# A change to a kernel

A Trainium2 kernel in raw Bass. Each change is traced through the code before it is run; then its result is given, and at the end why.

## The inputs

From the reference program:

~~~python
kernel_name = 'mk_gnn_preln_d4_gnn_r32_b6d6f2'
~~~

The reference program's inputs, by name, type and shape:

~~~text
x: float32 [3125, 128]
src: int32 [53125]
dst: int32 [53125]
edge_weight: float32 [53125]
L0_gnn_W: float32 [128, 256]
L0_gnn_b: float32 [128]
L1_gnn_W1: float32 [257, 128]
L1_gnn_b1: float32 [128]
L1_gnn_W2: float32 [128, 128]
L1_gnn_b2: float32 [128]
L1_gnn_U1: float32 [256, 128]
L1_gnn_c1: float32 [128]
L1_gnn_U2: float32 [128, 128]
L1_gnn_c2: float32 [128]
L2_gnn_W_emb: float32 [128, 128]
L2_gnn_b_emb: float32 [128]
L2_gnn_W1: float32 [128, 256]
L2_gnn_att_src1: float32 [2, 128]
L2_gnn_att_dst1: float32 [2, 128]
L2_gnn_b1: float32 [256]
L2_gnn_W2: float32 [256, 128]
L2_gnn_att_src2: float32 [1, 128]
L2_gnn_att_dst2: float32 [1, 128]
L2_gnn_b2: float32 [128]
L3_gnn_Wl1: float32 [128, 128]
L3_gnn_bl1: float32 [128]
L3_gnn_Wr1: float32 [128, 128]
L3_gnn_Wl2: float32 [128, 128]
L3_gnn_bl2: float32 [128]
L3_gnn_Wr2: float32 [128, 128]
~~~

## The kernel

This version passes the check below. Parts that the changes do not touch are left out, as marked.

~~~python
from contextlib import ExitStack
import numpy as np
import concourse.bass as bass
from concourse import mybir
N, D, E = 3125, 128, 53125
P = 125
W = N // P
EDGES = 128
TILES = -(-E // EDGES)
STEPS = TILES + W - 1
SK, SJ = 110, 4
Q = 20
QW = -(-N // Q)
NP = QW * Q
CSTEPS = TILES + QW - 1
CK, CJ = 52, 11
GCN_ROUNDS, GCN_STEPS, CNT_PER_ROUND = 44, 10, 13
TABLES = 5
GE = TABLES * EDGES
MSG_ROUNDS, MSG_SLOTS, HALF = 55, 8, 4
SUM_BANKS = (1, 2, 3, 6)
MAX_PARTS = ((0, 1600), (1600, N))
POOL_SLOTS = (1,)
GROUP = 5
GROUPS = W // GROUP
GC = GROUP * P
KEEP = 12
BIG = 3.0e38
SLOPE = 0.2
FIXED = 4096.0
PARTS = (2, 3)
# ... lines 32 to 35 left out
ALU = mybir.AluOpType
ACT = mybir.ActivationFunctionType
AX = mybir.AxisListType
RMAX = bass.bass_isa.ReduceOp.max
STAGES = (("steps", SJ), ("counts", CJ),
# ... lines 41 to 48 left out
def before(stage):
    n = 0
    for name, rounds in STAGES:
        if name == stage:
            return n
        n += rounds
    raise KeyError(stage)
def after(stage):
    return before(stage) + dict(STAGES)[stage]
def gnn(nc, a, out):
    ctx = ExitStack()
    with ctx:
        def sb(name, shape, dt=f32):
            return ctx.enter_context(nc.sbuf_tensor(name, shape, dt))
        sems = {}
        def sig(name):
            if name not in sems:
                sems[name] = ctx.enter_context(nc.semaphore(name))
            return sems[name]
        def dram(name, shape, dt=f32):
            return nc.dram_tensor(name, shape, dt).ap()
# ... lines 70 to 78 left out
        def nodes(ap):
            return ap.rearrange("(w p) d -> p w d", p=P)
        K = sb("K", [128, W, NP], f16)
        U = sb("U", [128, 11100])
# ... lines 83 to 94 left out
        KA = K[:, KEEP:, :].rearrange("p b d -> p (b d)").bitcast(f32)
        def carve(arena, words):
            at = [0]
            def take(*shape, dt=f32):
                size = int(np.prod(shape))
                need = size if dt in (f32, i32) else -(-size // 2)
                assert at[0] + need <= words, (at[0], need, words)
                v = arena[:, at[0]:at[0] + need]
                at[0] += need
                if dt is not f32:
                    v = v.bitcast(dt)[:, 0:size]
                if len(shape) == 2:
                    v = v.rearrange("p (a b) -> p a b", a=shape[0])
                elif len(shape) == 3:
                    v = v.rearrange("p (a b c) -> p a b c", a=shape[0], b=shape[1])
                return v
            return take
        UWORDS, KWORDS = 11100, (W - KEEP) * NP // 2
        take = carve(U, UWORDS)
        SRC = take(STEPS, dt=i32)
        LAST = take(STEPS)
        IK, CIK = take(STEPS, dt=i32), take(CSTEPS, dt=i32)
        SRCF = take(STEPS)
        WT = take(STEPS)
        KEY, SLO = take(CSTEPS, dt=f16), take(CSTEPS, dt=f16)
        HN = take(W, D)
# ... lines 121 to 125 left out
        take = carve(U, UWORDS)
        take(3 * STEPS + CSTEPS)
        macc = take(W, D + 1)
        MG = take(MSG_SLOTS, D)
        lasthot = take(MSG_SLOTS, P)
        Qc = take(MSG_SLOTS, D)
        take = carve(wts[:, :, :].rearrange("p a b -> p (a b)"), 8 * D)
# ... lines 133 to 135 left out
        take = carve(rowv_all, 4 * W)
        take(2 * W)
        again, spare = take(TABLES), take(1)
        take = carve(KA, KWORDS)
        X, H, Y, T, HT, QU = (take(W * D) for _ in range(6))
# ... lines 141 to 143 left out
        penb = [Y[:, (4 + n) * 512:(5 + n) * 512] for n in range(2)]
        relu, scan = T[:, 0:512], T[:, 512:1024]
        back = T[:, 1024:1024 + HALF * (D + 1)].rearrange("p (s c) -> p s c", s=HALF)
        take = carve(KA, KWORDS)
        st_i = take(SJ, 4 * EDGES, dt=i32)
        st_w = take(SJ, EDGES)
        st_f = [take(SJ, EDGES) for _ in range(4)]
        ct_i = take(CJ, 2 * EDGES, dt=i32)
        ct_f = [take(CJ, EDGES) for _ in range(5)]
        ct_q = take(CJ, EDGES, dt=i32)
        tl_i = take(TILES, dt=i32)
        tl_f = [take(TILES) for _ in range(5)]
        tl_q = take(TILES, dt=i32)
        stp = take(SJ, 6)
        ctp = take(CJ, 6)
        stp_i, ctp_i = take(2, SJ, dt=i32), take(2, CJ, dt=i32)
        take = carve(U, UWORDS)
        xw = take(W, D + 1)
        cols = take(12, W)
        AB = [take(2, GC) for _ in range(2)]
        zs = take(GROUP, GC)
        yg = take(GROUP, D)
        att = take(2, D)
        take = carve(U, UWORDS)
        take(W * (D + 1) + 12 * W + 4 * GC)
        ATT_T = take(W * D)
        macc_att = ATT_T[:, 0:N]
        take = carve(U, UWORDS)
        V1, V2, V3 = take(W * (D + 1)), take(W * D), take(N)
        hs1 = U[:, 0:W * (2 * D + 2) // 2].bitcast(f16).rearrange("p (w c) -> p w c", w=W)
        hs2 = U[:, 0:W * (3 * D + 2) // 2].bitcast(bf16).rearrange("p (w c) -> p w c", w=W)
        S1, S2, H3 = U[:, 0:W * D], U[:, W * (D + 1):W * (2 * D + 1)], U[:, UWORDS - W * D:]
        agg1 = S2.rearrange("p (w d) -> p w d", w=W)
        agg2 = U[:, W * (3 * D + 2) // 2:][:, 0:(GROUP - 1) * GROUPS * D].rearrange("p (w d) -> p w d", d=D)
        rest = U[:, W * (3 * D + 2) // 2:][:, 0:13 * D].rearrange("p (w d) -> p w d", d=D)
        def mean_of(v, g, w):
            if v == 0:
                where = agg1, g * GROUP + w
            elif w < GROUP - 1:
                where = agg2, g * (GROUP - 1) + w
            else:
                where = bias, g
            return where[0][0:P, bass.ds(where[1], 1), :].rearrange("p a d -> p (a d)")
        PS = ctx.enter_context(nc.psum_tensor("PS", [128, 8, 512], f32))
        pairs_of_banks = [PS[:, n:n + 2, :].rearrange("p b (j c) -> p (b j) c", c=128) for n in (0, 6)]
        def mm_of(n):
            return pairs_of_banks[n % 2]
        KB = K[:, 0:KEEP, :].rearrange("p b d -> p (b d)").bitcast(f32)
        take = carve(KB, KEEP * NP // 2)
# ... lines 193 to 197 left out
        def wide(v):
            return v[0:P, 0:W * D].rearrange("p (w d) -> p w d", w=W)
        def over_features(v):
            return v.unsqueeze(2).to_broadcast([P, W, D])
        def over_windows(v):
            return v.unsqueeze(1).to_broadcast([P, W, D])
        @block.sync
        def _(sp):
            def loads(name, *pairs):
                for dst, src in pairs:
                    sp.dma_start(dst, src).then_inc(sig(name), 16)
            loads("x_in", (wide(X0), nodes(a["x"])))
            loads("sched_in", (tl_i[0:SK], a["last"].partition_broadcast(SK)),
# ... lines 211 to 230 left out
            def edge_rows(q, half):
                part = lambda v: v[bass.ds(q * TABLES, TABLES), :].rearrange("s e -> (s e)")
                sp.dma_start(dst_hot[half][0:P], part(dl_d).partition_broadcast(P)).then_inc(sig(f"edges_in{half}"), 16)
                sp.dma_start(src_row[half], part(src_d).partition_broadcast(128)).then_inc(sig(f"edges_in{half}"), 16)
            sp.wait_ge(sig("rows_out"), 64)
            for half in range(2):
# ... lines 237 to 243 left out
            def region(n):
                return slice(n * W * D, (n + 1) * W * D if n < 5 else KWORDS)
# ... lines 246 to 267 left out
            loads("qrow_in", (QU[P:P + 1].rearrange("p (w d) -> p w d", w=W),
                              a["L1_wrow"].unsqueeze(1).to_broadcast([1, W, D])))
            sp.wait_ge(sig("dense_copied"), after("msg_P"))
            loads("p_out", (nodes(p_d), wide(Y)))
            def message_rows(q, half):
                part = lambda v: v[bass.ds(q * HALF, HALF), :].rearrange("s e -> (s e)")
                sp.dma_start(dlb[half][0:P], part(dl_d).partition_broadcast(P)).then_inc(sig(f"rows_in{half}"), 16)
                sp.dma_start(mrhs[half][P:P + 1], part(w_d).unsqueeze(0)).then_inc(sig(f"rows_in{half}"), 16)
            def segment_rows(q, half):
                sp.dma_start(penb[half], pen_d[bass.ds(q * HALF, HALF), :].rearrange("s e -> (s e)")
                             .partition_broadcast(128)).then_inc(sig(f"pen_in{half}"), 16)
            sp.wait_ge(sig("p_out"), 16)
            for half in range(2):
                message_rows(half, half)
                segment_rows(half, half)
            with sp.Fori(1, MSG_ROUNDS) as r:
                for half in range(2):
                    sp.wait_ge(sig("pre_ready"), r * 2 + (half - 1))
                    message_rows(r * 2 + half, half)
                    sp.wait_ge(sig("scan_ready"), r * 2 + half)
                    segment_rows(r * 2 + half, half)
            sp.wait_ge(sig("msg_ready"), MSG_ROUNDS * 2 + 1)
            later = ["L2_emb", "L2_W1a", "L2_W1b", "L2_W2a", "L2_W2b"]
            loads("wts2_in", *[(wts[:, n, :], a[b]) for n, b in enumerate(later)])
            sp.wait_ge(sig("x2_made"), 1)
            loads("x_out", (nodes(x_d), wide(X)))
            for n, stage in ((5, "msg_out"), (4, "gat_emb"), (2, "gat_eT"), (0, None), (3, "gat_x1")):
                if stage:
                    sp.wait_ge(sig("dense_copied"), after(stage))
                else:
                    sp.wait_ge(sig("x_out"), 16)
                loads("k_in", (KA[0:P, region(n)], k_d[:, region(n)]))
            loads("xw_out", (nodes(xw1_d), wide(H)))
            sp.wait_ge(sig("xw_out"), 16)
            loads("k_in", (KA[0:P, region(1)], k_d[:, region(1)]))
            loads("wts3_in", *[(wts[:, 5 + n, :], a[b]) for n, b in enumerate(("L3_Wl1", "L3_Wr1", "L3_Wl2"))])
            def store_out(sp, u, g):
                sp.wait_ge(sig("outs_free"), u * GROUPS + g + 1)
                loads("o_out", (o_d[u][g * GC:(g + 1) * GC, :].rearrange("(w p) d -> p w d", p=P), yg[0:P]))
            for u in range(3):
                if u == 1:
                    sp.wait_ge(sig("outs_ready"), GROUPS * u)
                    loads("xw_in", (xw[0:P, :, 0:D], nodes(xw1_d)))
                if u:
                    sp.wait_ge(sig("outs_free"), GROUPS * u)
                loads("att_in", *[(att[0:P, n, :], a[b].partition_broadcast(P))
                                  for n, b in enumerate((f"L2_src{u}", f"L2_dst{u}"))])
                sp.wait_ge(sig("dense_copied"), after(f"rows{u}"))
                loads("rowsAB_out", (rows_d[u].rearrange("a (w p) -> (a w) p", p=P),
                                     yg[0:2 * W].rearrange("p a b -> p (a b)")[:, 0:P]))
                sp.wait_ge(sig("rowsAB_out"), 16 * (u + 1))
                for g in range(GROUPS):
                    if g > 1:
                        sp.wait_ge(sig("min_ready"), (u * GROUPS + g - 1) * W)
                    loads(f"ab_in{g % 2}", (AB[g % 2][0:P], rows_d[u][:, g * GC:(g + 1) * GC].unsqueeze(0).to_broadcast([P, 2, GC])))
                    if g > 1:
                        store_out(sp, u, g - 2)
                store_out(sp, u, GROUPS - 2)
                store_out(sp, u, GROUPS - 1)
                if u == 1:
                    sp.wait_ge(sig("o_out"), 16 * 2 * GROUPS)
                    loads("o_in", (wide(V1), nodes(o_d[0])))
                    sp.wait_ge(sig("dense_copied"), after("gat_o0T"))
                    loads("o_in", (wide(V1), nodes(o_d[1])))
            sp.wait_ge(sig("dense_copied"), after("gat_x2"))
            loads("wts4_in", (wts[:, 0, :], a["L3_Wr2"]))
            sp.wait_ge(sig("o_out"), 16 * 3 * GROUPS)
            loads("x3_in", (wide(S1), nodes(x_d)), (wide(H3), nodes(o_d[2])))
            sp.wait_ge(sig("x3_made"), 1)
# ... lines 337 to 345 left out
        def _(pool):
# ... lines 347 to 357 left out
            def gather(dst, rows, index, sem):
                pool.indirect_dma_start(dst, None, rows, bass.IndirectOffsetOnAxis(ap=index, axis=0)).then_inc(sem, 16)
# ... lines 360 to 389 left out
            for u in range(3):
                pool.wait_ge(sig("range_in"), u + 1)
                pool.partition_all_reduce(scal[0:P, 2:4], scal[0:P, 0:2], P, RMAX).then_inc(sig("range_out"), 1)
                for g in range(GROUPS):
                    with pool.Fori(0, GROUPS) as q:
                        for i in POOL_SLOTS:
                            pool.wait_ge(sig("exp_ready"), q * GROUP + (u * W * GROUPS + g * W + i + 1))
                            nc.gpsimd.tensor_tensor(zs[0:P, i, :], zs[0:P, i, :],
                                                    K[0:P, bass.ds(q * GROUP + i, 1), g * GC:(g + 1) * GC]
                                                    .rearrange("p a d -> p (a d)"), ALU.mult).then_inc(sig("pool_z_ready"), 1)
        @block.scalar
        def _(act):
            def copy_round(n, pairs, func=ACT.Copy, **kw):
                act.wait_ge(sig("dense_ready"), n + 1)
                for dst, src in pairs:
                    ins = nc.scalar.activation(dst, src(mm_of(n)), func, **kw)
                ins.then_inc(sig("dense_copied"), 1)
            def turned(stage, dst):
                for g in range(GROUPS):
                    copy_round(before(stage) + g,
                               [(dst[:, g * GC:(g + 1) * GC].rearrange("p (w n) -> p w n", w=GROUP), lambda mm: mm[:, 0:GROUP, 0:P])])
            def straight(stage, dst):
                for g in range(GROUPS):
                    copy_round(before(stage) + g, [(dst[0:P, g * GROUP:(g + 1) * GROUP, 0:D], lambda mm: mm[0:P, 0:GROUP, :])])
            def roots(n):
                act.wait_ge(sig("root_in"), n)
                nc.scalar.activation(rowv[:, 1, :], rowv[:, 1, :], ACT.Sqrt).then_inc(sig("root_out"), 1)
            roots(1)
# ... lines 418 to 423 left out
            with act.Fori(0, GCN_ROUNDS) as r:
                def picked_copy(s):
                    k = r * GCN_STEPS + s
                    act.wait_ge(sig("picked_ready"), k + 3)
                    act.wait_ge(sig("summed"), k + (TABLES - 1))
                    nc.scalar.activation(picked[:, s % 2, :], PS[:, 2 + s % 2, 0:D], ACT.Copy,
                                         scale=WT[:, bass.ds(k, 1)])\
                        .then_inc(sig("picked_copied"), 1)
                def row_copy(s):
                    k = r * GCN_STEPS + s
                    act.wait_ge(sig("summed"), k + (TABLES + 1))
                    act.wait_ge(tabled[s % TABLES], r * 32 + 16 * (s // TABLES + 2))
                    nc.scalar.activation(rows[:, s % TABLES, :], PS[:, 6 + s % 2, 0:D], ACT.Copy)\
                        .then_inc(sig("rows_ready"), 1)
                for j in range(CNT_PER_ROUND):
                    m = r * CNT_PER_ROUND + j
                    act.wait_ge(sig("csum_ready"), m + 3)
                    act.wait_ge(sig("cnt_added"), m + (0 if j else 2))
                    nc.scalar.activation(cnt[0:P, j % 3, :], PS[0:P, 4 + j % 2, 0:W * Q], ACT.Copy)\
                        .then_inc(sig("cnt_copied"), 1)
                    if 2 <= j < 2 + GCN_STEPS:
                        picked_copy(j - 2)
                    if 3 <= j < 3 + GCN_STEPS:
                        row_copy(j - 3)
            act.wait_ge(sig("k_out4"), 16)
            turned("gcn_hT", HT)
            turned("gcn_aT", T)
# ... lines 451 to 454 left out
            straight("msg_P", wide(Y))
            act.wait_ge(sig("k_out5"), 16)
            straight("msg_Q", wide(QU))
            act.wait_ge(sig("qrow_in"), 16)
            act.wait_ge(sig("windows_in"), 32)
            act.wait_ge(sig("macc_zero"), 1)
            def windows_act(r):
                return nc.values_load_multi_w_load_instructions(
                    IK[0:1, bass.ds(r * MSG_SLOTS, MSG_SLOTS)], engines=[mybir.EngineType.Activation], min_val=0, max_val=W - 1,
                    skip_runtime_bounds_check_because="steps' windows lie in this range by their construction")[1]
            def projections(window, half):
                for s in range(HALF):
                    n = half * HALF + s
                    nc.scalar.activation(Qc[0:P + 1, n, :], QU[0:P + 1].rearrange("p (w d) -> p w d", w=W)
                                         [:, bass.ds(window[n], 1), :].rearrange("p a d -> p (a d)"), ACT.Copy)\
                        .then_inc(sig("q_copied"), 1)
            def relu_half(r, half):
                act.wait_ge(sig("pre_ready"), r * 2 + (half + 1))
                act.wait_ge(sig("msg_ready"), r * 2 + (half + 1))
                nc.scalar.activation(relu, PS[:, 4, :], ACT.Relu, bias=bcol[:, 0:1]).then_inc(sig("relu_done"), 1)
            def copy_back(r, half):
                act.wait_ge(sig("back_ready"), r * 2 + (half + 2))
                act.wait_ge(sig("sums_ready"), r * MSG_SLOTS + (half * HALF + 1))
                nc.scalar.activation(back[:, :, 0:D], PS[:, 0, :].rearrange("p (s d) -> p s d", s=HALF), ACT.Copy)\
                    .then_inc(sig("back_copied"), 1)
# ... lines 480 to 487 left out
                    relu_half(*after_)
                    copy_back(r, half)
            relu_half(MSG_ROUNDS - 1, 1)
            copy_back(MSG_ROUNDS - 1, 0)
            copy_back(MSG_ROUNDS - 1, 1)
            turned("msg_aT", T)
            for g in range(GROUPS):
                copy_round(before("msg_u") + g,
                           [(QU[:, g * GC:(g + 1) * GC].rearrange("p (w n) -> p w n", w=GROUP), lambda mm: mm[:, 0:GROUP, 0:P])],
                           ACT.Relu, bias=bcol[:, 1:2])
            straight("msg_out", wide(Y))
            roots(4)
            turned("gat_hT", HT)
            straight("gat_emb", wide(Y))
            turned("gat_eT", T)
            straight("gat_x0", xw)
            straight("gat_x1", wide(H))
            for u in range(3):
                copy_round(before(f"rows{u}"), [(yg[0:2 * W].rearrange("p a b -> p (a b)")[:, 0:P],
                                                 lambda mm: mm[0:2 * W, 0, 0:P])])
                def exponential(g, q, c):
                    b = q * GROUP + c
                    act.wait_ge(sig("min_ready"), q * GROUP + (u * W * GROUPS + g * W + c + 1))
                    nc.scalar.activation(zs[0:P, c, :], zs[0:P, c, :], ACT.Relu, bias=cols[0:P, 10, bass.ds(b, 1)])\
                        .then_inc(sig("held"), 1)
                    act.wait_ge(sig("held"), q * GROUP + (u * W * GROUPS + g * W + c + 1))
                    nc.scalar.activation(zs[0:P, c, :], zs[0:P, c, :], ACT.Exp, scale=-1.0).then_inc(sig("exp_ready"), 1)
                for g in range(GROUPS):
                    with act.Fori(0, GROUPS) as q:
                        for c in range(GROUP):
                            exponential(g, q, c)
                if u == 1:
                    for n, dst in enumerate((V3, V2)):
                        act.wait_ge(sig("elu_in"), n + 1)
                        nc.scalar.activation(V2[0:P], V2[0:P], ACT.Exp).then_inc(sig("elu_out"), 1)
                        turned(f"gat_o{n}T", dst)
                    straight("gat_x2", xw)
            roots(5)
            for v in range(2):
                with act.Fori(0, GROUPS) as g:
                    for w in range(GROUP):
                        i = g * GROUP + (v * W + w)
                        act.wait_ge(sig("sage_ready"), i + 1)
                        nc.scalar.activation(mean_of(v, g, w), PS[0:P, 3 + w, (PARTS[v] - 1) * D:PARTS[v] * D], ACT.Copy)\
                            .then_inc(sig("last_copied"), 1)
# ... lines 533 to 536 left out
        def _(dve):
# ... lines 538 to 540 left out
            def link(ins):
                done[0] += 1
                ins.then_inc(step, 1)
                dve.wait_ge(step, done[0])
            def root(n, out):
                dve.wait_ge(sig("root_out"), n)
                if out is not None:
                    link(v_.tensor_scalar_max(rowv[:, 1, :], rowv[:, 1, :], out))
                link(v_.reciprocal(rowv[:, 1, :], rowv[:, 1, :]))
            def normalise(x, h, t, n):
                link(v_.tensor_reduce(rowv[:, 0, :], x, AX.X, ALU.add))
                link(v_.tensor_scalar_mul(rowv[:, 0, :], rowv[:, 0, :], 1.0 / D))
                link(v_.tensor_tensor(h, x, over_features(rowv[:, 0, :]), ALU.subtract))
                link(v_.tensor_tensor(t, h, h, ALU.mult))
                link(v_.tensor_reduce(rowv[:, 1, :], t, AX.X, ALU.add))
                v_.tensor_scalar(rowv[:, 1, :], rowv[:, 1, :], 1.0 / D, 1e-5, ALU.mult, ALU.add)\
                    .then_inc(sig("root_in"), 1)
                root(n, None)
                v_.scalar_tensor_tensor(h, h, 0.0, over_features(rowv[:, 1, :]), ALU.max, ALU.mult).then_inc(sig("h_made"), 1)
            v_.memset(bias[:, :, :], 0.0).then_inc(sig("bias_zero"), 1)
            dve.wait_ge(sig("x_in"), 16)
            normalise(wide(X0), wide(H0), wide(T0), 1)
            def quotient(q, v, by, r, qi):
                link(v_.tensor_scalar_mul(qi, v, 1.0 / by))
                link(v_.tensor_copy(q, qi))
                link(v_.scalar_tensor_tensor(r, q, -float(by), v, ALU.mult, ALU.add))
                link(v_.scalar_tensor_tensor(q, r, 0.0, q, ALU.is_ge, ALU.add))
                link(v_.scalar_tensor_tensor(q, r, float(by), q, ALU.is_ge, ALU.add))
                link(v_.tensor_scalar_add(q, q, -1.0))
# ... lines 570 to 593 left out
            link(v_.tensor_tensor(f[2], part(st_i, 1), part(st_i, 2), ALU.is_equal))
            v_.tensor_scalar(f[2], f[2], -1.0, BIG, ALU.add, ALU.mult).then_inc(sig("step_rows"), 1)
            dve.wait_ge(sig("ctiles_in"), 16 * CJ)
            f = [v[0:CK] for v in ct_f]
# ... lines 598 to 606 left out
            v_.tensor_scalar_add(f[1], f[1], -1.0).then_inc(sig("cstep_rows"), 1)
            dve.wait_ge(sig("dense_copied"), after("counts"))
            dve.wait_ge(sig("rows_out"), 64)
            dve.wait_ge(sig("windows_out"), 32)
# ... lines 611 to 614 left out
            def windows_of(row, at, n, last):
                return nc.values_load_multi_w_load_instructions(
                    row[0:1, bass.ds(at, n)], engines=[mybir.EngineType.DVE], min_val=0, max_val=last,
                    skip_runtime_bounds_check_because="steps' windows lie in this range by their construction")[1]
            with dve.Fori(0, GCN_ROUNDS) as r:
                dve.wait_ge(sig("tables_zero"), 16 * 3 * TABLES)
                def destinations(half):
                    dve.wait_ge(sig(f"edges_in{half}"), r * 32 + 32)
                    v_.tensor_scalar(dst_hot[half][0:P], dst_hot[half][0:P], pidx[0:P], None, ALU.is_equal)\
                        .then_inc(sig("dst_hot_ready"), 1)
                def sources(half):
                    same = src_row[half].rearrange("p (t e) -> p t e", t=TABLES)
                    v_.tensor_tensor(same, same, SRCF[:, bass.ds(r * GCN_STEPS + half * TABLES, TABLES)].unsqueeze(2)
                                     .to_broadcast([128, TABLES, EDGES]), ALU.is_equal).then_inc(sig("same_ready"), 1)
                    dve.wait_ge(sig("same_ready"), r * 2 + (half + 1))
                def earlier_ones(s):
                    half, t = divmod(s, TABLES)
                    if t == 0:
                        dve.wait_ge(sig("index_ready"), r * 2 + (half + 1))
                    v_.scalar_tensor_tensor(bias[:, 1 + t, :], src_row[half][:, t * EDGES:(t + 1) * EDGES], 1.0, earlier,
                                            ALU.mult, ALU.mult, accum_out=again[:, t:t + 1]).then_inc(sig("again_made"), 1)
                def indices(half):
                    dve.wait_ge(sig("again_made"), r * GCN_STEPS + (half + 1) * TABLES)
                    v_.tensor_scalar(again, again, 0.0, spare, ALU.is_gt, ALU.mult).then_inc(sig("spare_made"), 1)
                    dve.wait_ge(sig("spare_made"), r * 2 + (half + 1))
                    for t in range(TABLES):
                        dve.wait_ge(tabled[t], r * 32 + 16 * (half + 1))
                    v_.tensor_tensor(index[:, half * TABLES:(half + 1) * TABLES], again, SRCF[:, bass.ds(r * GCN_STEPS + half * TABLES, TABLES)],
                                     ALU.max).then_inc(sig("index_ready"), 1)
                def count_hots(j):
                    m = r * CNT_PER_ROUND + j
                    dve.wait_ge(sig("csum_ready"), m + (1 if j else 2))
                    v_.tensor_scalar(khot[:, j % 2, :], keys[:, :], KEY[:, bass.ds(m, 1)], None, ALU.is_equal)
                    v_.tensor_scalar(slohot[:, j % 2, 0:P], keys[:, 0:P], SLO[:, bass.ds(m, 1)], None, ALU.is_equal)\
                        .then_inc(sig("chot_ready"), 1)
                def add_counts(j):
                    m = r * CNT_PER_ROUND + j
                    dve.wait_ge(sig("cnt_copied"), m + 3)
                    dve.wait_ge(sig("cnt_added"), m + 2)
                    part = K[0:P, :, bass.ds(cwindow[j] * Q, Q)]
                    v_.tensor_tensor(part, part, cnt[0:P, j % 3, :].rearrange("p (b d) -> p b d", b=W), ALU.add)\
                        .then_inc(sig("cnt_added"), 1)
# ... lines 657 to 673 left out
            X_, H_, Y_, T_ = wide(X), wide(H), wide(Y), wide(T)
            dve.wait_ge(sig("nb0_in"), 16)
            for t in range(1, TABLES):
                dve.wait_ge(sig(f"nb{t}_in"), 16)
                v_.tensor_tensor(Y_, Y_, wide((H, T)[t % 2]), ALU.add).then_inc(sig("nb_added"), 1)
                dve.wait_ge(sig("nb_added"), t)
            dve.wait_ge(sig("x_in"), 32)
            dve.wait_ge(sig("dense_copied"), after("gcn_out"))
            dve.wait_ge(sig("wts_in"), 16 * 19)
            link(v_.tensor_tensor(Y_, Y_, over_windows(bias[0:P, 0, :]), ALU.add))
            link(v_.tensor_tensor(T_, Y_, Y_, ALU.mult))
            v_.tensor_reduce(rowv[:, 1, :], T_, AX.X, ALU.add).then_inc(sig("root_in"), 1)
            root(2, 1e-12)
            link(v_.tensor_tensor(Y_, Y_, over_features(rowv[:, 1, :]), ALU.mult))
            link(v_.tensor_tensor(X_, X_, Y_, ALU.add))
            normalise(X_, H_, T_, 3)
            dve.wait_ge(sig("dense_copied"), after("msg_Q"))
            v_.memset(macc[0:P], 0.0)
            v_.memset(carry[:, :], -BIG)
            v_.memset(back[:, :, D:D + 1], 1.0).then_inc(sig("macc_zero"), 1)
            def destination_hots(r, half):
                dve.wait_ge(sig(f"rows_in{half}"), r * 32 + 32)
                v_.tensor_scalar(mrhs[half][0:P], dlb[half][0:P], pidx[0:P], None, ALU.is_equal)\
                    .then_inc(sig("mrhs_ready"), 1)
            def last_hots(r, half):
                for s in range(HALF):
                    n = half * HALF + s
                    v_.tensor_scalar(lasthot[:, n, :], ramp[:, 0:P], LAST[:, bass.ds(r * MSG_SLOTS + n, 1)], None,
                                     ALU.is_equal).then_inc(sig("last_ready"), 1)
            def running_max(r, half):
                q = r * 2 + half
                dve.wait_ge(sig(f"pen_in{half}"), r * 16 + 16)
                dve.wait_ge(sig("msg_ready"), q + 2)
                dve.wait_ge(sig("back_ready"), q + 1)
                dve.wait_ge(sig("carried"), q + 1)
                v_.tensor_tensor_scan(scan, penb[half], PS[:, 5, :], carry[:, 0:1], ALU.add, ALU.max)\
                    .then_inc(sig("scan_ready"), 1)
                dve.wait_ge(sig("scan_ready"), q + 2)
                v_.tensor_copy(carry[:, :], scan[:, HALF * EDGES - 1:HALF * EDGES]).then_inc(sig("carried"), 1)
            def add_maxima(r, half, window):
                for s in range(HALF):
                    n = half * HALF + s
                    dve.wait_ge(sig("sums_ready"), r * MSG_SLOTS + (n + 2))
                    dve.wait_ge(sig("sums_added"), r * MSG_SLOTS + (n + HALF))
                    part = macc[0:P, bass.ds(window[n], 1), :].rearrange("p a d -> p (a d)")
                    v_.tensor_tensor(part, part, PS[0:P, SUM_BANKS[s], 0:D + 1], ALU.add).then_inc(sig("sums_added"), 1)
# ... lines 720 to 732 left out
            last_hots(r, 1)
            running_max(r, 1)
            add_maxima(r, 0, window)
            add_maxima(r, 1, window)
            dve.wait_ge(sig("sums_added"), STEPS + HALF)
            link(v_.tensor_tensor(H_, over_features(macc[0:P, :, D]), over_windows(bias[0:P, 1, :]), ALU.mult))
            v_.tensor_tensor(H_, H_, macc[0:P, :, 0:D], ALU.add).then_inc(sig("agg_made"), 1)
            dve.wait_ge(sig("dense_copied"), after("msg_out"))
            link(v_.tensor_tensor(Y_, Y_, over_windows(bias[0:P, 2, :]), ALU.add))
            link(v_.tensor_tensor(X_, X_, Y_, ALU.add))
            v_.engine_nop().then_inc(sig("x2_made"), 1)
            normalise(X_, H_, T_, 4)
            dve.wait_ge(sig("dense_copied"), after("gat_emb"))
            v_.tensor_tensor(Y_, Y_, over_windows(bias[0:P, 3, :]), ALU.add).then_inc(sig("emb_made"), 1)
            c = lambda n: cols[0:P, n, :]
            def scores_in(u, g):
                each = (GROUPS + 1 - g % 2) // 2
                return sig(f"ab_in{g % 2}"), 16 * (u * each + g // 2 + 1)
            for u in range(3):
                if u == 1:
                    dve.wait_ge(sig("xw_in"), 16)
                else:
                    dve.wait_ge(sig("dense_copied"), after(("gat_x0", None, "gat_x2")[u]))
                dve.wait_ge(sig("att_in"), 32 * (u + 1))
                v_.memset(xw[0:P, :, D:D + 1], 1.0)
                for n in range(2):
                    link(v_.tensor_tensor(wide(ATT_T), xw[0:P, :, 0:D], over_windows(att[0:P, n, :]), ALU.mult))
                    link(v_.tensor_reduce(c(n), wide(ATT_T), AX.X, ALU.add))
                link(v_.tensor_reduce(scal[0:P, 0:1], c(0), AX.X, ALU.max))
                link(v_.tensor_reduce(scal[0:P, 1:2], c(0), AX.X, ALU.min))
                v_.tensor_scalar_mul(scal[0:P, 1:2], scal[0:P, 1:2], -1.0).then_inc(sig("range_in"), 1)
                dve.wait_ge(sig("range_out"), u + 1)
                link(v_.tensor_tensor(scal[0:P, 4:5], scal[0:P, 2:3], scal[0:P, 3:4], ALU.add))
                link(v_.tensor_scalar_max(scal[0:P, 5:6], scal[0:P, 4:5], 1e-30))
                link(v_.reciprocal(scal[0:P, 5:6], scal[0:P, 5:6]))
                link(v_.tensor_scalar(c(2), c(0), scal[0:P, 3:4], scal[0:P, 5:6], ALU.add, ALU.mult))
                link(v_.tensor_scalar_min(c(2), c(2), 1.0))
                if u == 0:
                    dve.wait_ge(sig("k_in"), 16 * 6)
                    for b in range(W):
                        part = K[0:P, b, b * P:(b + 1) * P]
                        ins = v_.tensor_tensor(part, part, ident[0:P, 0:P], ALU.add)
                    link(ins)
                for d0, d1 in MAX_PARTS:
                    v_.memset(macc_att[0:P, d0:d1], 0.0).then_inc(sig("max_step"), 1)
                with dve.Fori(0, W) as b:
# ... lines 779 to 794 left out
                link(v_.tensor_scalar_mul(c(10), c(0), -SLOPE))
                v_.scalar_tensor_tensor(c(8), c(1), -SLOPE, c(6), ALU.mult, ALU.add).then_inc(sig("ab_made"), 1)
                def minimum(g, q, i):
                    dve.wait_ge(sig("z_used"), q * GROUP + (u * W * GROUPS + g * W + i + 1))
                    v_.scalar_tensor_tensor(zs[0:P, i, :], AB[g % 2][0:P, 0, :], cols[0:P, 9, bass.ds(q * GROUP + i, 1)],
                                            AB[g % 2][0:P, 1, :], ALU.add, ALU.min).then_inc(sig("min_ready"), 1)
                def counted(g, q, i):
                    if i not in POOL_SLOTS:
                        dve.wait_ge(sig("exp_ready"), q * GROUP + (u * W * GROUPS + g * W + i + 1))
                        v_.tensor_tensor(zs[0:P, i, :], zs[0:P, i, :],
                                         K[0:P, bass.ds(q * GROUP + i, 1), g * GC:(g + 1) * GC].rearrange("p a d -> p (a d)"),
                                         ALU.mult).then_inc(sig("z_ready"), 1)
                dve.wait_ge(*scores_in(u, 0))
                minimum(0, 0, 0)
                minimum(0, 0, 1)
                for g in range(GROUPS):
# ... lines 811 to 823 left out
                    dve.wait_ge(sig("rowsAB_out"), 16 * (u + 1))
                    dve.wait_ge(sig("o_out"), 16 * (u * GROUPS + g))
                    link(v_.tensor_scalar_add(scal[0:P, 8:13], PS[0:P, 3:8, D], 1e-16))
                    link(v_.reciprocal(scal[0:P, 8:13], scal[0:P, 8:13]))
# ... lines 828 to 855 left out
            v_.tensor_copy(hs1[0:P, :, D:2 * D], t_).then_inc(sig("parts_made"), 1)
            def split(src):
                v_.memset(hs2[0:P, :, 3 * D:3 * D + 2], 1.0)
                for w0, w1 in ((0, 13), (13, W)):
                    parts, left = hs2[0:P, w0:w1], rest[0:P, 0:w1 - w0]
                    link(v_.tensor_copy(parts[:, :, 0:D], src[:, w0:w1]))
                    link(v_.tensor_tensor(left, src[:, w0:w1], parts[:, :, 0:D], ALU.subtract))
                    link(v_.tensor_copy(parts[:, :, D:2 * D], left))
                    link(v_.tensor_tensor(left, left, parts[:, :, D:2 * D], ALU.subtract))
                    ins = v_.tensor_copy(parts[:, :, 2 * D:3 * D], left)
                    if w0 == 0:
                        link(ins)
                ins.then_inc(sig("parts_made"), 1)
            for v in range(2):
# ... lines 870 to 875 left out
                        def chained(ins):
                            nonlocal n
                            n += 1
                            ins.then_inc(step, 1)
                            dve.wait_ge(step, g * (4 * GROUP) + (base + n))
# ... lines 881 to 892 left out
                if v == 0:
                    dve.wait_ge(sig("dense_copied"), after("sage1_out"))
                    link(v_.tensor_tensor(wide(H3), wide(H3), over_windows(bias[0:P, 7, :]), ALU.add))
                    link(v_.tensor_scalar_max(wide(H3), wide(H3), 0.0))
                    split(wide(H3))
            dve.wait_ge(sig("x4_in"), 16)
            for g in range(GROUPS):
                dve.wait_ge(sig("dense_copied"), before("sage2_out") + g + 1)
                h_, x_ = (wide(v)[:, g * GROUP:(g + 1) * GROUP] for v in (H3, X))
                link(v_.tensor_tensor(h_, h_, bias[0:P, 8, :].unsqueeze(1).to_broadcast([P, GROUP, D]), ALU.add))
                v_.scalar_tensor_tensor(h_, h_, 0.0, x_, ALU.max, ALU.add).then_inc(sig("x4_made"), 1)
        @block.tensor
        def _(pe):
            mmul = nc.tensor.matmul
            def rounds(stage, ins, *ready):
                for name, value in ready:
                    pe.wait_ge(sig(name), value)
                if before(stage):
                    pe.wait_ge(sig("dense_copied"), before(stage))
                for g in range(dict(STAGES)[stage]):
                    n = before(stage) + g
                    if n > 1:
                        pe.wait_ge(sig("dense_copied"), n - 1)
                    for last in ins(g, mm_of(n)):
                        pass
                    last.then_inc(sig("dense_ready"), 1)
            def turn(src):
                def ins(g, mm):
                    for w in range(GROUP):
                        yield nc.tensor.transpose(mm[:, w, 0:P], src[0:P, g * GROUP + w, 0:D], ident[0:P, 0:P])
                return ins
            def project(*pairs):
                def ins(g, mm):
                    for w in range(GROUP):
                        at = (g * GROUP + w) * P
                        for i, (nodes_T, block_) in enumerate(pairs):
                            yield mmul(mm[0:P, w, :], nodes_T[:, at:at + P], wts[:, block_, :],
                                       start=i == 0, stop=i == len(pairs) - 1)
                return ins
            def columns(views, size):
                def ins(j, mm):
                    for i, v in enumerate(views):
                        yield nc.tensor.transpose(mm[:, i, 0:size], v[0:size, j, :], ident[0:size, 0:size])
                return ins
# ... lines 937 to 942 left out
                def pick(s):
                    k = r * GCN_STEPS + s
                    half, t = divmod(s, TABLES)
                    pe.wait_ge(sig("dst_hot_ready"), r * 2 + (half + 1))
                    pe.wait_ge(sig("picked_copied"), k + 1)
                    mmul(PS[:, 2 + s % 2, 0:D], dst_hot[half][0:P, t * EDGES:(t + 1) * EDGES],
                         HN[0:P, bass.ds(window[s], 1), :].rearrange("p a d -> p (a d)"), start=True, stop=True)\
                        .then_inc(sig("picked_ready"), 1)
                def add_up(s):
                    k = r * GCN_STEPS + s
                    half, t = divmod(s, TABLES)
                    pe.wait_ge(sig("same_ready"), r * 2 + (half + 1))
                    pe.wait_ge(sig("picked_copied"), k + 3)
                    pe.wait_ge(sig("rows_ready"), k + 1)
                    mmul(PS[:, 6 + s % 2, 0:D], src_row[half][:, t * EDGES:(t + 1) * EDGES], picked[:, s % 2, :],
                         start=True, stop=True).then_inc(sig("summed"), 1)
# ... lines 959 to 991 left out
            def second_layer(r, half):
                pe.wait_ge(sig("relu_done"), r * 2 + (half + 2))
                pe.wait_ge(sig("scan_ready"), r * 2 + (half + 1))
                mmul(PS[:, 5, :], wts[:, 4, :], relu, start=True, stop=True).then_inc(sig("msg_ready"), 1)
            def turn_back(r, half):
                pe.wait_ge(sig("scan_ready"), r * 2 + (half + 2))
                pe.wait_ge(sig("back_copied"), r * 2 + (half + 1))
                for s in range(HALF):
                    last = nc.tensor.transpose(PS[:, 0, s * EDGES:(s + 1) * EDGES], scan[:, s * EDGES:(s + 1) * EDGES],
                                               ident[:, :])
                last.then_inc(sig("back_ready"), 1)
            def pick_last(r, half):
                pe.wait_ge(sig("back_copied"), r * 2 + (half + 2))
                for s in range(HALF):
                    n = half * HALF + s
                    pe.wait_ge(sig("last_ready"), r * MSG_SLOTS + (n + 1))
                    pe.wait_ge(sig("sums_added"), r * MSG_SLOTS + (n + 1))
                    mmul(PS[0:P, SUM_BANKS[s], 0:D + 1], lasthot[:, n, :], back[:, s, :], start=True, stop=True)\
                        .then_inc(sig("sums_ready"), 1)
# ... lines 1011 to 1025 left out
            def hidden(g, mm):
                for w in range(GROUP):
                    at = (g * GROUP + w) * P
                    mmul(mm[:, w, 0:P], wts[:, 5, :], HT[:, at:at + P], start=True, stop=False)
                    yield mmul(mm[:, w, 0:P], wts[:, 6, :], T[:, at:at + P], start=False, stop=True)
# ... lines 1031 to 1038 left out
            for u in range(3):
# ... lines 1040 to 1043 left out
                        at = (g * GROUP + w) * P
                        last = nc.tensor.transpose(pairs_of_banks[0][0:P, w, 0:P], macc_att[0:P, at:at + P], ident[0:P, 0:P])
                    last.then_inc(sig("max_turned"), 1)
                rounds(f"rows{u}", lambda g, mm: [nc.tensor.transpose(
                    mm[0:2 * W, 0, 0:P], cols[0:P, 7:9, :].rearrange("p a w -> p (a w)"), ident[0:P, 0:P])],
                    ("ab_made", u + 1), ("max_reduced", (u + 1) * GROUPS))
                def chunk(g, b, i, first, b_round=0):
                    by_pool = i in POOL_SLOTS
                    slots = [x for x in range(GROUP) if (x in POOL_SLOTS) == by_pool]
                    q = 0 if isinstance(b, int) else b_round
                    pe.wait_ge(sig("pool_z_ready" if by_pool else "z_ready"),
                               q * len(slots) + ((u * GROUPS + g) * GROUPS * len(slots) + slots.index(i) + 1))
                    rows = xw[0:P, b, :] if isinstance(b, int) else xw[0:P, bass.ds(b, 1), :].rearrange("p a d -> p (a d)")
                    for w in range(GROUP):
                        last = mmul(PS[0:P, 3 + w, 0:D + 1], zs[0:P, i, w * P:(w + 1) * P], rows,
                                    start=first, stop=False, skip_group_check=True)
                    last.then_inc(sig("z_used"), 1)
                    return last
                for g in range(GROUPS):
                    at = u * W * GROUPS + g * W
                    pe.wait_ge(sig("outs_free"), u * GROUPS + g)
                    for i in range(GROUP):
                        chunk(g, i, i, i == 0)
                    with pe.Fori(1, GROUPS) as q:
                        for i in range(GROUP):
                            chunk(g, q * GROUP + i, i, False, q)
                    pe.wait_ge(sig("z_used"), at + W + GROUP)
                    pe.sem_inc(sig("outs_ready"), 1)
                if u == 1:
                    for n in range(2):
                        rounds(f"gat_o{n}T", turn(V1[:, 0:W * D].rearrange("p (w d) -> p w d", w=W)), ("elu_made", n + 1))
                    rounds("gat_x2", project((V3, 3), (V2, 4)))
            for v in range(2):
                pe.wait_ge(sig("parts_made"), v + 1)
                hs, size = (hs1, hs2)[v], PARTS[v] * D + 1
                with pe.Fori(0, GROUPS) as g:
                    for w in range(GROUP):
# ... lines 1081 to 1086 left out
                def means_turned(g, mm, v=v):
                    for w in range(GROUP):
                        yield nc.tensor.transpose(mm[:, w, 0:P], mean_of(v, g, w), ident[0:P, 0:P])
# ... lines 1090 to 1093 left out
def kernel(**inputs):
# ... lines 1095 to 1098 left out
    src, dst, w = (g[k] for k in ("src", "dst", "edge_weight"))
# ... lines 1100 to 1106 left out
    arrays = {
# ... lines 1108 to 1111 left out
        "ramp": np.tile(np.arange(128, dtype=np.float32), (128, 1)),
        "keys": np.tile(np.arange(W * Q, dtype=np.float16), (128, 1)),
# ... lines 1114 to 1129 left out
    a = {k[3:]: nc.dram_tensor(k, v.shape, mybir.dt.from_np(v.dtype), kind="ExternalInput").ap() for k, v in arrays.items()}
    out = nc.dram_tensor("out", (N, D), f32, kind="ExternalOutput").ap()
# ... lines 1132 to 1135 left out
~~~

## The check

Each version is built for the chip and then run in the instruction-level simulator with its race detector on. The run must end, and the outputs must be finite and agree with the reference within bounds. A version can fail by a data race, a semaphore race, a deadlock, NaN or inf, wrong values, a read of memory that it has not written, or a refusal by the build. The simulator fills memory that was never written with NaN and refuses most reads of bytes that still belong to an earlier tile. The race detector takes semaphore waits and drains, with what follows from them, as order. Queue order serves between TensorE's matmuls and transposes, except in the row-tile case below; on another engine it does not order a compute instruction's write after an earlier compute instruction's read, whatever the distance. It also counts as data races, when nothing orders them, two engines on one PSUM bank and 32-partition quadrant, reads included; two matmuls from different row tiles of one tiling mode into one bank and quadrant; and two Pool instructions in which different Q7 cores both read or both write the same 16 partitions, the cores being counted from each operand's start partition. A wait on an engine's compute instruction covers its earlier compute instructions. Most reads of SBUF or PSUM bytes last written under another tensor's name are refused, padding included.

## Change 1, to the kernel above

~~~diff
--- before.py
+++ after.py
@@ -159,13 +159,13 @@
         stp_i, ctp_i = take(2, SJ, dt=i32), take(2, CJ, dt=i32)
         take = carve(U, UWORDS)
         xw = take(W, D + 1)
-        cols = take(12, W)
+        cols = take(14, W)
         AB = [take(2, GC) for _ in range(2)]
         zs = take(GROUP, GC)
         yg = take(GROUP, D)
-        att = take(2, D)
+        atts = [take(2, D) for _ in range(2)]
         take = carve(U, UWORDS)
-        take(W * (D + 1) + 12 * W + 4 * GC)
+        take(W * (D + 1) + 14 * W + 4 * GC)
         ATT_T = take(W * D)
         macc_att = ATT_T[:, 0:N]
         take = carve(U, UWORDS)
@@ -289,6 +289,11 @@
             sp.wait_ge(sig("msg_ready"), MSG_ROUNDS * 2 + 1)
             later = ["L2_emb", "L2_W1a", "L2_W1b", "L2_W2a", "L2_W2b"]
             loads("wts2_in", *[(wts[:, n, :], a[b]) for n, b in enumerate(later)])
+            def attention_vectors(u):
+                loads(f"att{u}_in", *[(atts[u % 2][0:P, n, :], a[b].partition_broadcast(P))
+                                      for n, b in enumerate((f"L2_src{u}", f"L2_dst{u}"))])
+            attention_vectors(0)
+            attention_vectors(1)
             sp.wait_ge(sig("x2_made"), 1)
             loads("x_out", (nodes(x_d), wide(X)))
             for n, stage in ((5, "msg_out"), (4, "gat_emb"), (2, "gat_eT"), (0, None), (3, "gat_x1")):
@@ -299,6 +304,7 @@
                 loads("k_in", (KA[0:P, region(n)], k_d[:, region(n)]))
             loads("xw_out", (nodes(xw1_d), wide(H)))
             sp.wait_ge(sig("xw_out"), 16)
+            sp.wait_ge(sig("second_scored"), 1)
             loads("k_in", (KA[0:P, region(1)], k_d[:, region(1)]))
             loads("wts3_in", *[(wts[:, 5 + n, :], a[b]) for n, b in enumerate(("L3_Wl1", "L3_Wr1", "L3_Wl2"))])
             def store_out(sp, u, g):
@@ -308,10 +314,9 @@
                 if u == 1:
                     sp.wait_ge(sig("outs_ready"), GROUPS * u)
                     loads("xw_in", (xw[0:P, :, 0:D], nodes(xw1_d)))
-                if u:
+                if u == 2:
                     sp.wait_ge(sig("outs_free"), GROUPS * u)
-                loads("att_in", *[(att[0:P, n, :], a[b].partition_broadcast(P))
-                                  for n, b in enumerate((f"L2_src{u}", f"L2_dst{u}"))])
+                    attention_vectors(u)
                 sp.wait_ge(sig("dense_copied"), after(f"rows{u}"))
                 loads("rowsAB_out", (rows_d[u].rearrange("a (w p) -> (a w) p", p=P),
                                      yg[0:2 * W].rearrange("p a b -> p (a b)")[:, 0:P]))
@@ -748,16 +753,23 @@
             def scores_in(u, g):
                 each = (GROUPS + 1 - g % 2) // 2
                 return sig(f"ab_in{g % 2}"), 16 * (u * each + g // 2 + 1)
+            def scores(u, src, to):
+                dve.wait_ge(sig(f"att{u}_in"), 32)
+                for n in range(2):
+                    link(v_.tensor_tensor(wide(ATT_T), src, over_windows(atts[u % 2][0:P, n, :]), ALU.mult))
+                    link(v_.tensor_reduce(c(to + n), wide(ATT_T), AX.X, ALU.add))
             for u in range(3):
                 if u == 1:
-                    dve.wait_ge(sig("xw_in"), 16)
+                    for n in range(2):
+                        link(v_.tensor_copy(c(n), c(11 + n)))
                 else:
                     dve.wait_ge(sig("dense_copied"), after(("gat_x0", None, "gat_x2")[u]))
-                dve.wait_ge(sig("att_in"), 32 * (u + 1))
-                v_.memset(xw[0:P, :, D:D + 1], 1.0)
-                for n in range(2):
-                    link(v_.tensor_tensor(wide(ATT_T), xw[0:P, :, 0:D], over_windows(att[0:P, n, :]), ALU.mult))
-                    link(v_.tensor_reduce(c(n), wide(ATT_T), AX.X, ALU.add))
+                    link(v_.memset(xw[0:P, :, D:D + 1], 1.0))
+                    scores(u, xw[0:P, :, 0:D], 0)
+                if u == 0:
+                    dve.wait_ge(sig("dense_copied"), after("gat_x1"))
+                    scores(1, H_, 11)
+                    v_.engine_nop().then_inc(sig("second_scored"), 1)
                 link(v_.tensor_reduce(scal[0:P, 0:1], c(0), AX.X, ALU.max))
                 link(v_.tensor_reduce(scal[0:P, 1:2], c(0), AX.X, ALU.min))
                 v_.tensor_scalar_mul(scal[0:P, 1:2], scal[0:P, 1:2], -1.0).then_inc(sig("range_in"), 1)
@@ -1059,6 +1071,8 @@
                                     start=first, stop=False, skip_group_check=True)
                     last.then_inc(sig("z_used"), 1)
                     return last
+                if u == 1:
+                    pe.wait_ge(sig("xw_in"), 16)
                 for g in range(GROUPS):
                     at = u * W * GROUPS + g * W
                     pe.wait_ge(sig("outs_free"), u * GROUPS + g)
~~~

### Trace

1. The diff, in order.
- U carve: `cols` grows to 14 rows, `att` becomes two `atts`, and the ATT_T skip grows to match.
- Sync: `attention_vectors(0)` and `(1)` load after `wts2_in`, on new semaphores `att0_in` and `att1_in`.
- Sync: `second_scored` is awaited before `k_in` region 1 (H).
- Sync: the loads of `att_in` go; only u=2 loads later, on `att2_in`.
- Vector: `scores` is new. At u=0 it also scores H into c(11), c(12). At u=1 these are copied to c(0), c(1), and the waits on `xw_in` and `att_in` and the memset of the ones column go.
- Tensor: `xw_in` is awaited before the u=1 chunks.

2. Carve. W=25, D=128, GC=625. `xw` is 0..3225, `cols` 3225..3575, AB 3575..6075, `zs` 6075..9200, `yg` 9200..9840, `atts[0]` 9840..10096, `atts[1]` 10096..10352. The assert limit is 11100. The skip is 3225+350+2500=6075, so ATT_T is 6075..9275 and `macc_att` 6075..9200. ATT_T covers `zs` and the first 75 words of `yg`, as it did from 6025 before. It misses `atts`.

3. Do the early loads hit live bytes? They follow `sp.wait_ge(sig("msg_ready"), MSG_ROUNDS * 2 + 1)`, that is 111. `running_max` for q waits for q+2, so 111 is the last second layer, q=109. Transposes, last-row picks and adds may remain. STEPS=440 and CSTEPS=572, so the message carve starts at 1892: `macc` to 5117, `MG` to 6141, `lasthot` to 7141, `Qc` to 8165. Word 9840 is beyond them all. The first carve's unseen buffers follow HN, whose end is 6544; their printed uses are in rounds that end before the messages start. Nothing printed touches 9840..10352 at that time.

4. Lifetime of `atts`. `scores(0)` waits for `att0_in` ≥ 32 and `scores(1)` for `att1_in` ≥ 32; each semaphore gets two increments of 16 and is awaited only at the full sum. The Trainium skill says that only a DMA's full count means that its data landed, and 32 needs both. For u=2, `atts[0]` is overwritten after `outs_free` ≥ 10, long after the linked reads of u=0. V3 ends at 9550, so the ELU work between u=1 and u=2 does not cover it. H3 (7900..11100) is loaded only after all `o_out`, by which time `scores(2)` is done.

5. Does H hold x1 at `scores(1, H_, 11)`? ACT writes it in `straight("gat_x1", wide(H))`, and DVE waits for `dense_copied` ≥ `after("gat_x1")`. The next writer is the `k_in` load of region 1. Sync now waits for `second_scored`, which `engine_nop` raises after a linked reduce, so every read of H has completed. `xw_out` only reads H alongside.

6. Could that wait form a cycle? DVE needs `att0_in`, `att1_in` and `gat_x1`. Sync issues both loads before `x2_made`, and PE and ACT reach `gat_x1` from `emb_made`, which DVE raised earlier. DVE waits for `k_in` ≥ 96 only after raising `second_scored`. Sync then issues the sixth region. The chain runs one way.

7. DVE order inside `scores`: each multiply and each reduce is linked, so the second multiply overwrites ATT_T after the first reduce. This matters, since the skill warns that the DRAIN after every DVE op does not make a read after a write safe on this engine. `macc_att` is cleared after the last linked reduce. All tensor inputs start at partition 0.

8. Do c(11) and c(12) survive to u=1? Printed uses are c(0), c(1), c(2), c(6) to c(10), with 7:9 transposed. Row 12 is new. Row 11 existed before, and lines 779 to 794, 811 to 823 and 828 to 855 are left out, so a scratch use there cannot be excluded. Thirteen rows would have served rows 11 and 12; fourteen leave row 13 idle. Besides `scores(1, H_, 11)`, no printed line writes row 11 in u=0. V2 overlays `cols` only in the ELU part, after u=1 has used them.

9. The ones column at u=1. The memset at u=0 wrote `xw[:, :, 128]`; `xw_in` writes columns 0 to 127 only, and V1 is loaded only after u=1's `o_out` count reaches 160. The ones remain. At u=2, after `gat_x2`, V1 has destroyed them and the memset runs again.

10. `xw_in` itself. Sync issues it after `outs_ready` ≥ 5, which PE raises once its last u=0 chunk is used. DVE no longer reads `xw` at u=1; PE is the only printed reader, and it waits for `xw_in` ≥ 16 before `chunk`. Sync does not need anything of u=1 to issue it, so PE's wait cannot hang.

11. What else did the removed waits order? `xw_in` told DVE that PE had finished with `zs`, which `macc_att` now overwrites. DVE also reads `PS[0:P, 3:8, D]` for g=4 at the end of u=0; the wait before it is in lines 811 to 823. Pool and ACT uses of `zs` precede PE's chunks.

12. `yg` is harder. The last u=0 store reads it, and ACT's rows1 copy writes it at u=1. The printed `o_out` wait at g=4 asks for 64, which covers stores 0 to 3 only. Did `xw_in` or `att_in` cover store 4? Both were issued after it, but the skill says DMA completion is not FIFO per issuing engine, so neither proved it landed. Before the change, DVE's ATT_T at u=1 already wrote 75 words of `yg`, with no printed wait on store 4. An order in DVE's left-out tail (828 to 855) would serve ACT too, through `ab_made` and `dense_ready`. The kernel elsewhere spends a wait on `xw_out` before overwriting H from the same queue, so it does not lean on queue order. The new u=1 path writes less of `yg` than the old one; the left-out tail is the deciding place.

13. Semaphore counts: `att0_in`, `att1_in`, `att2_in` and `second_scored` replace `att_in`, three more in all. Copies at u=1 write c(0), c(1), whose u=0 readers precede later linked DVE steps.

14. Weighing. The riskiest new access is the read of H for the second scoring, closed by `sp.wait_ge(sig("second_scored"), 1)` on one side and the `gat_x1` wait on the other. Residual risks are row 11 (wrong values) and the last store's read of `yg` (a race), both resting on unprinted lines. The printed lines show no fault, so the forecast is a pass.

Verdict before the run: it passes the check (chance of passing: 66 in 100).

### Result

The version failed with a data race.

~~~text
RaceCondition: Single-core race (core 0)
WRITE(U) without proper synchronization with prior op READ(U) that updates o_out to 80, but this WRITE only waited on o_out >= 64. The prior op is SDMA packets on HWDGE queue of SP (qSPDynamicHW) engines 0,1,2,3,4 (#602 on engine 0).
Prior Instruction I-271 :  SP DMACopy wait:S[outs_free]>=5 out=[dt.float32@o0_d_set+320000:[[128, 125], [16000, 5], [1, 128]]] in=[dt.float32@U_set+9200:[[11100, 125], [128, 5], [1, 128]]] queue=qSPDynamicHW mode=Copy oob_is_err=True cce_op=AluOpType.bypass single_packet=False ant_dge_precooked=True  update:S[o_out]+=16
Current Instruction I-1975 : ACT Activation wait:S[dense_ready]>=87 out=[dt.float32@U_set+9200:[[11100, 50], [1, 125]]] in=[dt.float32@PS_set:[[4096, 50], [1, 125]], 0, 1, 0] func=ActivationFunctionType.Copy  update:S[dense_copied]++1
~~~

## Trying a fix

Step 12 named these accesses but dismissed the wait that ordered them. I-271 is the fifth store of u=0: it follows `outs_free` >= 5, reads `yg` at word 9200 and raises `o_out` to 80. I-1975 is ACT's rows1 copy into the same words; the order reaching it counts only 64, the last group's DVE wait, 16 * 4. Before the change DVE waited for `xw_in` at u=1. That load follows the store on the SP queue over the same 125 partitions, so on each shared ring its writes come after the store's reads. Through `ab_made` and `dense_ready` this reached ACT. Removing DVE's `xw_in` and `att_in` waits at u=1 lost it. A repair must bring `o_out` >= 80 before the copy; ACT, the writer, is the direct place. At u=2 `att2_in` still orders it.

~~~diff
--- before.py
+++ after.py
@@ -509,4 +509,5 @@
             straight("gat_x1", wide(H))
             for u in range(3):
+                act.wait_ge(sig("o_out"), 16 * GROUPS * u)
                 copy_round(before(f"rows{u}"), [(yg[0:2 * W].rearrange("p a b -> p (a b)")[:, 0:P],
                                                  lambda mm: mm[0:2 * W, 0, 0:P])])
~~~

ACT now waits for 0, 80 and 160, the full sums of all stores issued before each rows copy, so the store's read of `yg` has ended. Those stores need only DVE's `outs_free`, so no cycle arises. The next store follows the copy through `dense_copied`, so no uncounted increment races. Row 11 of `cols` may be used in left-out lines and give wrong values; that is the main remaining risk, and a pass is likely. Chance of passing: 83 in 100.

The patched version passed the check.

The run confirms that the patch cures the race; the patched version was not run on a chip. The wait for 0 at u=0 orders nothing, and 160 at u=2 repeats an order already there. Against "Those stores need only DVE's `outs_free`": sync also passes `dense_copied` and `min_ready` waits of the same u first; no cycle follows, since all precede ACT's next rows copy. Against "A repair must bring `o_out` >= 80 before the copy": a wait of ACT for `xw_in` >= 16 at u=1, not tried, would order the pair too, since on each shared ring that load's writes come after the store's reads. Row 11 gave no wrong values.

## Why change 1 failed

The Trainium skill's page on DMA decides the case: within one queue of one engine, a completed later descriptor proves that an earlier one has finished reading, though not writing. Before the change, `dve.wait_ge(sig("xw_in"), 16)` used that. PE's new `xw_in` wait stands after the rows1 transpose, so ACT inherits nothing from it. On a chip, too, nothing orders the pair; the version was not run on one.

The trace in hindsight. Step 12 found the very pair and left it open. It asked whether `xw_in` or `att_in` proved that store 4 had "landed", where overwriting `yg` needs only that the store has finished reading. The remark that completion is not FIFO per issuing engine concerns DMAs spread over different sets of engines; here every shape has 125 partitions, hence the same five rings.

So "with no printed wait on store 4" overlooked the old kernel's protection, a printed wait on a later load. Step 12 then left the question to the unprinted DVE tail, and step 14 called the matter residual and forecast a pass. Step 14's "The printed lines show no fault" is false: they show the only printed order of the pair being removed.

Step 12 had itself found that the printed wait for 64 covers stores 0 to 3 only, and the new `pe.wait_ge(sig("xw_in"), 16)` visibly follows the rows{u} round. Its `xw_out` comparison proves nothing: a wait spent at one place does not show that queue order goes unused at another, and for `yg` the old kernel did lean on it.

The row 11 doubt of step 8 did not bear out: the patched version keeps row 11 as it is. The word offsets of steps 2 to 4 hold.

To carry over. When a change moves or removes a wait on a DMA, list the earlier DMAs on the same rings whose source reads that wait also covered, and check each later write to those sources for an order of its own.
